# A change to a kernel

A Trainium2 kernel in raw Bass. Each change is traced through the code before it is run; then its result is given, and at the end why.

## The inputs

From the reference program:

~~~python
kernel_name = 'mk_gnn_preln_d4_gnn_r32_2ffb07'
~~~

The reference program's inputs, by name, type and shape:

~~~text
x: float32 [3125, 64]
src: int32 [103125]
dst: int32 [103125]
edge_type_16: int32 [103125]
edge_type_8: int32 [103125]
edge_weight1: float32 [103125, 1]
node_type_4: int32 [3125]
L0_gnn_weight: float32 [8, 64, 64]
L0_gnn_h_bias: float32 [64]
L0_gnn_loop_weight: float32 [64, 64]
L1_gnn_weight: float32 [16, 64, 64]
L2_gnn_weight1: float32 [64, 64]
L2_gnn_weight2: float32 [64, 64]
L3_gnn_Wk: float32 [4, 64, 64]
L3_gnn_Wq: float32 [4, 64, 64]
L3_gnn_Wv: float32 [4, 64, 64]
L3_gnn_Wa: float32 [4, 64, 64]
L3_gnn_rel_att: float32 [4, 8, 16, 16]
L3_gnn_rel_msg: float32 [4, 8, 16, 16]
L3_gnn_rel_pri: float32 [4, 8]
~~~

## The kernel

This version passes the check below. Parts that the changes do not touch are left out, as marked.

~~~python
from contextlib import ExitStack
import concourse.bass as bass
# ... lines 3 to 8 stand in the diff
ACT = mybir.ActivationFunctionType
AX_X = mybir.AxisListType.X
N = 3125
E = 103125
D = 64
NW = -(-N // P)
NP = NW * P
NB = NW + 1
EC = -(-E // P)
# ... lines 18 to 20 left out
T = 832
# ... lines 22 to 25 left out
G = 16
G3 = 8
AW = 68
WPB = 7
# ... lines 30 to 35 stand in the diff
EPS = 1e-5
FAR = 1.0e30
def acc_at(w):
    return (w // WPB) * BANK + (w % WPB) * AW
class Steps:
    def __init__(self, engine, sem):
        self.engine, self.sem, self.done, self.at, self.per = engine, sem, 0, None, 0
    def after(self, instruction):
        self.then(instruction)
        self.wait()
# ... lines 46 to 48 left out
    def wait(self, but=0):
        now = self.done - but if self.at is None else self.at * self.per + (self.done - but)
        self.engine.wait_ge(self.sem, now)
    def enter(self, index, per, first=0):
        self.at, self.per, self.entered = index, per, self.done
        self.done -= first * per
    def leave(self, turns, first=0):
        assert self.done + first * self.per - self.entered == self.per, (self.done, self.entered, self.per)
        self.at, self.done = None, self.entered + self.per * turns
class Group:
    def __init__(self, turn, half):
        self.turn, self.half, self.n = turn, half, turn * 2 + half
    def next(self):
        return Group(self.turn + self.half, 1 - self.half)
    def prev(self):
        return Group(self.turn - (1 - self.half), 1 - self.half)
    def second(self):
        return isinstance(self.n, int) and self.n == 1
def gnn_kernel(nc, x, src, dst, edge_type_16, edge_type_8, edge_weight1, node_type_4, w0, bias0,
# ... lines 68 to 74 stand in the diff
    with ExitStack() as ctx:
        def sb(name, shape, dt=F32):
            return ctx.enter_context(nc.sbuf_tensor(name, shape, dt))
        def sem(name):
            return ctx.enter_context(nc.semaphore(name))
        acc = ctx.enter_context(nc.psum_tensor("acc", [P, ACC_BANKS * BANK], F32))
        work = ctx.enter_context(nc.psum_tensor("work", [P, 4 * BANK], F32))
        def bank(i):
            return work[:, i * BANK:(i + 1) * BANK]
        ident = sb("ident", [P, P])
        identb = sb("identb", [P, P], BF16)
        before = sb("before", [P, P])
        ones = sb("ones", [P, P])
        iota = sb("iota", [P, T])
        iotab = sb("iotab", [P, P], BF16)
        part_i = sb("part_i", [P, 1], I32)
        part = sb("part", [P, 1])
        zeros = sb("zeros", [P, BANK], BF16)
        minus_far = sb("minus_far", [P, 1])
        half = sb("half", [P, 2])
        xs = sb("xs", [P, NW, D])
        hs = sb("hs", [P, NW, D])
# ... lines 97 to 102 stand in the diff
        local = sb("local", [P, T])
        weight = sb("weight", [P, T])
        winrow = sb("winrow", [P, T])
        acc_off = sb("acc_off", [P, T], I32)
        q_off = sb("q_off", [P, T], I32)
# ... lines 108 to 114 stand in the diff
        def cut(n, dt=F32):
            a = scratch[:, spos[0]:spos[0] + n]
            spos[0] += n
            assert spos[0] <= SCRATCH
            return a.bitcast(dt) if dt != F32 else a
        raw_src, raw_dst, raw_t16, raw_t8 = (cut(EC, I32) for _ in range(4))
# ... lines 121 to 123 left out
        win = cut(EC)
        isb = cut(EC)
# ... lines 126 to 128 left out
        pos_i = cut(EC, I32)
        recs_in = cut(EC * REC, I32).rearrange("p (c r) -> p c r", r=REC)
        far_edges = cut((T - EC) * REC, I32).rearrange("p (c r) -> p c r", r=REC)
        spos[0] = 0
        hT2 = cut(NP)
        typeT = cut(NP)
        hm = [cut(NP), cut(NP)]
        assert spos[0] <= SCRATCH
        types_i = hm[1].bitcast(I32)
        twice = hm[0].rearrange("p (w c) -> p w c", c=P)
        kvT = sb("kvT", [P, NP])
        q_parts = sb("q_parts", [P, 3, NW * D], BF16)
# ... lines 141 to 147 stand in the diff
        cur = sb("cur", [P, 2])
        small = sb("small", [P, 8])
        small_i = sb("small_i", [P, 2], I32)
# ... lines 151 to 157 stand in the diff
        wq_sb = sb("wq_sb", [P, 2, D])
# ... lines 159 to 161 left out
        pri = sb("pri", [D, R3])
# ... lines 163 to 174 stand in the diff
            return a.rearrange("p (g c) -> p g c", c=cols)
# ... lines 176 to 194 left out
        diff = [sb(f"diff{i}", [P, G3 * H]) for i in range(2)]
# ... lines 196 to 202 stand in the diff
        s_clear = sem("s_clear")
# ... lines 204 to 210 left out
        s_tiles = sem("s_tiles")
# ... lines 212 to 217 stand in the diff
        s_unpacked = sem("s_unpacked")
        s_sorted = sem("s_sorted")
        s_recs = [sem(f"s_recs{i}") for i in range(2)]
        s_clear3 = sem("s_clear3")
        s_weights3 = sem("s_weights3")
        s_types = sem("s_types")
        s_free3 = sem("s_free3")
# ... lines 225 to 230 left out
        class Layer:
            def __init__(self, n):
                self.norm = sem(f"l{n}_norm")
                if n != 2:
                    self.turned = sem(f"l{n}_turned")
# ... lines 236 to 248 stand in the diff
            def __init__(self, n):
                self.hots = sem(f"p{n}_hots")
# ... lines 251 to 254 left out
                self.scal = sem(f"p{n}_scal")
# ... lines 256 to 264 left out
        s_msg = sem("s_msg")
# ... lines 266 to 271 stand in the diff
        PAIRS = G3 // 2
        assert NG3 % 2 == 0
        TURNS = T // (2 * G)
# ... lines 275 to 280 stand in the diff
        s_comb, s_added = sem("s_comb"), sem("s_added")
        def store_table(sp, lay, table, width):
            rows = table.rearrange("(w p r) d -> w p (r d)", p=P, r=width // table.shape[1])
            for w in range(NW):
                sp.wait_ge(lay.taken[w % 2], w // 2 + 1)
                sp.dma_start(rows[w], piece(w, width)).then_inc(lay.stored[w % 4], 16)
# ... lines 287 to 290 left out
        def wait_stored(engine, lay):
            for i in range(4):
                engine.wait_ge(lay.stored[i], 16 * ((NW + 3 - i) // 4))
        def finish(sp):
            sp.wait_ge(s_final, 1)
            sp.dma_start(out[0:(NW - 1) * P, :].rearrange("(w p) d -> p w d", p=P), xs[:, 0:NW - 1, :]).then_inc(s_out, 16)
            sp.dma_start(out[(NW - 1) * P:N, :], xs[0:LASTN, NW - 1, :]).then_inc(s_out, 16)
            sp.wait_ge(s_out, 32)
        def load_group(sp, g):
            _, starts = nc.values_load_multi_w_load_instructions(
                start_i[0:1, bass.ds(g.n * G, G)], engines=[sp.engine], min_val=0, max_val=(T - 1) * P,
                skip_runtime_bounds_check_because="starts are sums of counts of edges")
# ... lines 303 to 308 stand in the diff
                for g in range(-(-NW // 4)):
                    n = min(4, NW - 4 * g) * P
                    act.wait_ge(L[0].turned, g + 1)
                    nc.scalar.activation(hT[0:D, g * 4 * P:g * 4 * P + n], bank(g % 2)[0:D, 0:n], ACT.Copy).then_inc(L[0].turned_sb, 1)
            if k == 3:
                for c in range(CHUNKS):
                    n = min(BANK, NP - c * BANK)
                    act.wait_ge(s_kvp, c + 1)
# ... lines 317 to 342 stand in the diff
                if w % 4 == 0 and w >= 8:
# ... lines 344 to 347 left out
        def node_pe(pe, k):
# ... lines 349 to 354 stand in the diff
                last = nc.tensor.matmul(acc[:, b * BANK:(b + 1) * BANK], identb[:, :], zeros[:, :], start=True, stop=False, skip_group_check=True)
            if k == 2:
                return
            pe.wait_ge(lay.norm, 1)
            turn_pe(pe, lay.turned, lay.turned_sb, D, lambda w: hs[:, w, :])
            wts = (w0_sb, w1_sb)[k]
            R = (R0, R1)[k]
            pe.wait_ge(s_weights, 16 * (5 + R0))
            for w in range(NW):
                pe.wait_ge(lay.turned_sb, w // 4 + 1)
                if w == 0:
# ... lines 366 to 403 stand in the diff
                if w % 4 == 0 and w >= 8:
# ... lines 405 to 418 left out
        def norm_dve(dve, steps, k):
            after = steps.after
            def wide(a):
# ... lines 422 to 448 left out
        def take_table(engine, lay, parity, width):
            for w in range(NW):
# ... lines 451 to 453 left out
                if w >= 4:
                    engine.wait_ge(lay.stored[w % 4], 16 * (w // 4))
                o = piece(w, width)
                i = work[:, w % 2 * 2 * BANK:w % 2 * 2 * BANK + width]
                if parity == 0:
                    nc.vector.tensor_copy(o, i).then_inc(lay.taken[0], 1)
                else:
# ... lines 461 to 518 stand in the diff
                a = acc[:, b * BANK:b * BANK + n * AW].rearrange("p (w c) -> p w c", c=AW)[:, :, 0:D]
                if k == 0:
                    ins = nc.vector.tensor_tensor(xs[:, ws, :], xs[:, ws, :], a, ALU.add)
                elif k == 1:
# ... lines 523 to 534 stand in the diff
                    nc.vector.tensor_copy(kvT[:, cols], bank(g % 2)[:, 0:cols.stop - cols.start]).then_inc(s_catT, 1)
                for g in range(-(-NW // 8)):
                    n = min(8, NW - 8 * g)
                    ws = slice(8 * g, 8 * g + n)
                    dve.wait_ge(s_comb, g + 1)
                    after(nc.vector.tensor_tensor(cs[:, ws, :], bank(2 + g % 2)[:, 0:n * D].rearrange("p (w d) -> p w d", d=D),
                                                  hist[:, 1, ws].unsqueeze(2).broadcast_to([P, n, D]), ALU.mult))
                    nc.vector.tensor_tensor(xs[:, ws, :], xs[:, ws, :], cs[:, ws, :], ALU.add).then_inc(s_added, 1)
                dve.wait_ge(s_added, -(-NW // 8))
        def types_dve(dve, steps, n):
            dve.wait_ge(s_types, 16 * n)
            steps.after(nc.vector.tensor_copy(typeT[:, 0:N], types_i[:, 0:N]))
            steps.after(nc.vector.memset(typeT[:, N:NP], -1.0))
        def read_falls(engine):
            _, (value,) = nc.values_load_multi_w_load_instructions(
                falls_i[0:1, 0:1], engines=[engine.engine], min_val=0, max_val=EC * P,
                skip_runtime_bounds_check_because="it is a count of edges")
            return value
        def scatter_records(pool):
            with pool.Fori(0, EC // (2 * RB)) as it:
                for h in range(2):
                    pool.wait_ge(s_recst, it * 2 + (h + 1))
# ... lines 557 to 562 left out
        def rel3_pe(pe):
            pe.wait_ge(s_weights3, 16 * W3)
            pe.wait_ge(L[1].taken[1], NW // 2)
            for r in range(R3):
                last = nc.tensor.transpose(bank(2)[0:D, r * D:(r + 1) * D], att[:, r, :], ident[0:D, 0:D])
            last.then_inc(s_attp, 1)
            pe.wait_ge(s_attT, 1)
            for r in range(R3):
                last = nc.tensor.matmul(bank(3)[0:D, r * D:(r + 1) * D], attT[:, r, :], attT[:, r, :], start=True, stop=True)
            last.then_inc(s_relp, 1)
# ... lines 573 to 739 left out
            def step(g, first=False, left=2):
                if not first:
                    spread(g.prev(), range(1), g.second())
                if g.half == 0:
                    offsets[:] = load_offsets(pe, q_off, g.next(), (NW - 1) * D, min(left, 2))
                if left > 0:
                    pick(g.next(), offsets[g.half * G3:], first)
                if not first:
                    spread(g.prev(), range(1, 2), g.second())
                pe.wait_ge(s_parts, g.n + 1)
                if not first:
                    pe.wait_ge(s_partsT, g.n)
                nc.tensor.transpose(bank(3).bitcast(BF16)[0:3 * G3 * H, 0:P], a_parts[:, :, :].rearrange("p s c -> p (s c)"), identb[:, :]).then_inc(s_partsp, 1)
                if left > 1:
                    turn(g.next().next(), False)
                if not first:
                    spread(g.prev(), range(2, PAIRS), g.second())
# ... lines 757 to 770 left out
            def step(g, first=False, left=2):
                act.wait_ge(P1.hotT, g.n + 1)
                if not (first or g.second()):
                    act.wait_ge(s_mx, g.n * PAIRS - PAIRS)
                nc.scalar.activation(far[g.half].rearrange("p g e -> p (g e)"), hotT[g.half].rearrange("p g e -> p (g e)"), ACT.Identity,
                                     bias=minus_far[:, :], scale=FAR).then_inc(s_farm, 1)
                act.wait_ge(s_partsp, g.n + 1)
                nc.scalar.activation(partsT[g.half][:, :], bank(3).bitcast(BF16)[0:3 * G3 * H, 0:P], ACT.Copy).then_inc(s_partsT, 1)
                if left > 1:
                    turn(g.next().next(), False)
# ... lines 781 to 847 left out
            def step(g, first=False, left=2):
                if left > 1:
                    front(g.next().next(), False)
                if left > 0:
                    difference(g.next())
                    weigh(g.next())
# ... lines 854 to 880 left out
            def step(g, first=False, left=2):
                if left > 0:
                    pick(g.next(), first)
                if left > 1:
                    turn(g.next().next(), False)
                if g.half == 0:
                    offsets[:] = load_offsets(pe, acc_off, g, acc_at(NW - 1), 2)
                pe.wait_ge(s_hot3, g.n + 1)
                pe.wait_ge(s_msg, g.n + 1)
                pe.sem_inc(pe_held, 1)
                for j in range(G3):
                    last = nc.tensor.matmul(acc[:, bass.ds(offsets[g.half * G3 + j], AW)], hot3[g.half][:, j, :], msg[g.half][:, j, :], start=False, stop=False, skip_group_check=True)
                last.then_inc(s_sum, 1)
# ... lines 894 to 918 left out
            def step(g, first=False, left=2):
                if left > 0:
                    exponential(g.next(), first)
                    widen(g.next(), first)
                if left > 1:
                    turn(g.next().next(), False)
# ... lines 925 to 969 left out
                skip_runtime_bounds_check_because="tiles' windows are below NW")
            return offsets
        def pipeline(engine, step, steps=None, per=0):
# ... lines 973 to 985 left out
        def _(sp):
# ... lines 987 to 998 left out
            with sp.Fori(1, TURNS) as it:
                for h in range(2):
                    sp.wait_ge(s_recs[h], it * (16 * G))
# ... lines 1002 to 1009 stand in the diff
            types()
            store_table(sp, L[3], table3, R3 * 2 * D)
            scores_sp(sp)
            sums_sp(sp)
            sp.wait_ge(s_free3, 2)
            types()
            finish(sp)
        @block.scalar
        def _(act):
            act.wait_ge(s_clear, 2)
            act.dma_start(xs[:, 0:NW - 1, :], x[0:(NW - 1) * P, :].rearrange("(w p) d -> p w d", p=P)).then_inc(s_nodes, 16)
            act.dma_start(xs[0:LASTN, NW - 1, :], x[(NW - 1) * P:N, :]).then_inc(s_nodes, 16)
            act.dma_start(w0_sb[0:D, :, :], w0.rearrange("r i o -> i r o")).then_inc(s_weights, 16)
            act.dma_start(w1_sb[0:D, :, :], w1.rearrange("r i o -> i r o")).then_inc(s_weights, 16)
# ... lines 1024 to 1029 left out
            for i in range(2):
                rows = slice(i * D, (i + 1) * D)
                for weights, o, cols in ((wk, wkv_sb, slice(0, D)), (wv, wkv_sb, slice(D, P)), (wq, wq_sb, slice(0, D)), (wa, wa_sb, slice(0, D))):
                    act.dma_start(o[rows, :, cols], weights.rearrange("(j i) r c -> i r j c", i=2)[i]).then_inc(s_weights3, 16)
            for h in range(H):
                rows = slice(h * HS, (h + 1) * HS)
# ... lines 1036 to 1043 left out
        def _(pool):
# ... lines 1045 to 1068 left out
            with pool.Else():
                pool.dma_start(records[0:EC * P, :].rearrange("(p c) r -> p (c r)", p=P), recs_in[:, :, :].rearrange("p c r -> p (c r)")).then_inc(s_copied, 16)
# ... lines 1071 to 1077 stand in the diff
        def _(pe):
            pe.wait_ge(s_const, 1)
            node_pe(pe, 0)
            for i in range(2):
                pe.wait_ge(L[0].taken[i], (NW + 1 - i) // 2)
# ... lines 1083 to 1085 left out
            nc.tensor.matmul(work[0:NB, BANK:BANK + 1], totals[:, 0:NB], ones[:, 0:1], start=True, stop=True).then_inc(s_off, 1)
            pe.wait_ge(s_cnt, 1)
# ... lines 1088 to 1105 stand in the diff
            sums_pe(pe)
            output3_pe(pe)
        @block.vector
        def _(dve):
            steps = Steps(dve, s_dve)
            dve.memset(raw_dst[:, LASTP:EC], NW * P).then_inc(s_dve, 1)
            dve.memset(raw_next[:, LASTP - 1:EC], NW * P).then_inc(s_dve, 1)
            for a in (raw_src, raw_t8, raw_t16):
                dve.memset(a[:, LASTP:EC], 0).then_inc(s_dve, 1)
            dve.memset(raw_w[:, LASTP:EC], 0.0).then_inc(s_dve, 1)
            dve.wait_ge(s_dve, 6)
# ... lines 1117 to 1136 stand in the diff
            after(nc.vector.tensor_scalar(half[:, 1:2], half[:, 0:1], 2.0, None, ALU.add))
# ... lines 1138 to 1148 left out
            nc.vector.scalar_tensor_tensor(recs_in[:, :, 0], raw_src, float(R0), raw_t8, ALU.mult, ALU.add)
# ... lines 1150 to 1164 stand in the diff
                for j in range(7):
                    steps.wait(but=min(j, 3))
                    steps.then(nc.vector.tensor_scalar((isb, cum, picked, pos)[j % 4], win, buckets[:, j:j + 1], None, ALU.is_equal, ALU.add,
                                                       accum_out=totals[:, bass.ds(i * 7 + j, 1)]))
# ... lines 1169 to 1189 left out
            for c in range(2):
                cols = slice(c * HALF_T, (c + 1) * HALF_T)
                nc.vector.tensor_copy(winrow[:, cols], work[:, c * BANK:c * BANK + HALF_T])
# ... lines 1193 to 1198 stand in the diff
                after(nc.vector.tensor_tensor(geq[:, :], geq[:, :], local[:, :], ALU.add))
# ... lines 1200 to 1203 left out
            with dve.If(read_falls(dve) > 0):
# ... lines 1205 to 1220 left out
                with dve.Fori(1, EC // (2 * RB)) as it:
                    for h in range(2):
# ... lines 1223 to 1225 left out
                        nc.vector.tensor_copy(stage_rec[h][:, :, :], recs_in[:, bass.ds(it * (2 * RB) + h * RB, RB), :]).then_inc(s_recst, 1)
            for k in range(3):
                if k > 0:
                    norm_dve(dve, steps, k)
                if k < 2:
                    table_dve(dve, steps, k)
                else:
# ... lines 1233 to 1239 stand in the diff
            maxima_dve(dve, steps)
# ... lines 1241 to 1261 left out
~~~

## The check

Each version is built for the chip and then run in the instruction-level simulator with its race detector on. The run must end, and the outputs must be finite and agree with the reference within bounds. A version can fail by a data race, a semaphore race, a deadlock, NaN or inf, wrong values, a read of memory that it has not written, or a refusal by the build. The simulator fills memory that was never written with NaN and refuses most reads of bytes that still belong to an earlier tile. The race detector takes semaphore waits and drains, with what follows from them, as order. Queue order serves between TensorE's matmuls and transposes, except in the row-tile case below; on another engine it does not order a compute instruction's write after an earlier compute instruction's read, whatever the distance. It also counts as data races, when nothing orders them, two engines on one PSUM bank and 32-partition quadrant, reads included; two matmuls from different row tiles of one tiling mode into one bank and quadrant; and two Pool instructions in which different Q7 cores both read or both write the same 16 partitions, the cores being counted from each operand's start partition. A wait on an engine's compute instruction covers its earlier compute instructions. Most reads of SBUF or PSUM bytes last written under another tensor's name are refused, padding included.

## Change 1, to the kernel above

~~~diff
--- before.py
+++ after.py
@@ -3,6 +3,7 @@
 from concourse import mybir
 P = 128
 F32 = mybir.dt.float32
+F16 = mybir.dt.float16
 BF16 = mybir.dt.bfloat16
 I32 = mybir.dt.int32
 ALU = mybir.AluOpType
@@ -30,6 +31,11 @@
 BANK = 512
 SCRATCH = 17 * T
 ACC_BANKS = -(-NW // WPB)
+SW = -(-NW // 2)
+AC = SW * P
+DW = D + 1
+WIDE = 8
+WB = 4
 R0, R1, R3 = 8, 16, 8
 NT = 4
 H, HS = 4, 16
@@ -68,7 +74,7 @@
                loop0, w1, w2a, w2b, wk, wq, wv, wa, rel_att, rel_msg, rel_pri, out):
     table0 = nc.dram_tensor("table0", [NP * R0, D], F32, kind="Internal").ap()
     table1 = nc.dram_tensor("table1", [NP * R1, D], F32, kind="Internal").ap()
-    table2 = nc.dram_tensor("table2", [NP, D], F32, kind="Internal").ap()
+    counts = nc.dram_tensor("counts", [2 * NW, P, AC], F32, kind="Internal").ap()
     table3 = nc.dram_tensor("table3", [NP * R3, 2 * D], F32, kind="Internal").ap()
     records = nc.dram_tensor("records", [T * P, REC], I32, kind="Internal").ap()
     messages = nc.dram_tensor("messages", [T // G3, P, G3 * D], F32, kind="Internal").ap()
@@ -97,6 +103,11 @@
         cs = sb("cs", [P, NW, D])
         stat = sb("stat", [P, 4, NW])
         hist = sb("hist", [P, 2, NW])
+        need = sb("need", [P, T], I32)
+        ends = sb("ends", [1, NB], I32)
+        iotas = sb("iotas", [P, AC], F16)
+        degp = sb("degp", [P, 2 * SW, NW])
+        junk = sb("junk", [P, P], BF16)
         recs = sb("recs", [P, T, REC], I32)
         row8 = sb("row8", [P, T], I32)
         row16 = sb("row16", [P, T], I32)
@@ -108,7 +119,7 @@
         start_i = sb("start_i", [P, T], I32)
         iota_i = q_off
         digits = sb("digits", [P, 4 * T])
-        src_lo, src_hi, dst_lo, dst_hi = (digits[:, i * T:(i + 1) * T] for i in range(4))
+        keep = [digits[:, i * AC:(i + 1) * AC] for i in range(2)]
         tile_max = digits
         scratch = sb("scratch", [P, SCRATCH])
         spos = [0]
@@ -141,7 +152,7 @@
         hT = kvT
         totals = sb("totals", [P, CB])
         buckets = sb("buckets", [P, 7])
-        hcount = sb("hcount", [P, 2 * NW])
+        srci = sb("srci", [P, G], I32)
         falls = sb("falls", [P, 1])
         falls_i = sb("falls_i", [1, 1], I32)
         offs = sb("offs", [P, NB])
@@ -151,7 +162,7 @@
         geq = sb("geq", [P, T])
         deltab = sb("deltab", [P, P])
         w0_sb = sb("w0_sb", [D + 1, R0, D])
-        w1_sb = sb("w1_sb", [D + 1, R1, D])
+        w1_sb = sb("w1_sb", [D, R1, D])
         loop_sb = sb("loop_sb", [D + 1, D])
         w2_sb = sb("w2_sb", [P, D])
         wkv_sb = sb("wkv_sb", [P, 2, P])
@@ -163,12 +174,15 @@
         att = sb("att", [D, R3, D])
         stage_row = [sb(f"stage_row{i}", [P, RB], I32) for i in range(2)]
         stage_rec = [sb(f"stage_rec{i}", [P, RB, REC], I32) for i in range(2)]
-        stage_f = [sb(f"stage_f{i}", [P, 4, G]) for i in range(2)]
+        stage_f = [sb(f"stage_f{i}", [P, 2, G]) for i in range(2)]
         spos[0] = 0
         hot = [cut(G * P).rearrange("p (g d) -> p g d", d=P) for i in range(2)]
         hotb = [cut(G * P // 2, BF16).rearrange("p (g d) -> p g d", d=P) for i in range(2)]
-        hot_hi = [cut(G * NW // 2, BF16).rearrange("p (g d) -> p g d", d=NW) for i in range(2)]
-        ring = cut(2 * G * AW).rearrange("p (h g c) -> p h g c", h=2, c=AW)
+        wide = [cut(AC // 2, BF16) for i in range(WIDE)]
+        ring = kvT[:, 0:2 * G * D].rearrange("p (h g c) -> p h g c", h=2, c=D)
+        spos[0] = NW * P
+        hext = cut(NW * DW).rearrange("p (w c) -> p w c", c=DW)
+        block_in = [cut(AC) for i in range(5)] + [kvT[:, 0:AC]]
         spos[0] = 0
         def tiles3(cols, dt=F32):
             a = cut(G3 * cols // (2 if dt == BF16 else 1), dt)
@@ -196,7 +210,7 @@
         den = sb("den", [P, NW, H])
         evac = [sb(f"evac{i}", [P, 2 * BANK]) for i in range(2)]
         s_dve, s_pool = sem("s_dve"), sem("s_pool")
-        pool_held, pe_held, dve_held, sp_held = (sem(f"{e}_held") for e in ("pool", "pe", "dve", "sp"))
+        pool_held, pe_held, dve_held, sp_held, act_held = (sem(f"{e}_held") for e in ("pool", "pe", "dve", "sp", "act"))
         s_edges = sem("s_edges")
         s_nodes = sem("s_nodes")
         s_weights = sem("s_weights")
@@ -212,6 +226,7 @@
         s_geq = sem("s_geq")
         s_win = sem("s_win")
         s_starts = sem("s_starts")
+        s_ends = sem("s_ends")
         s_far = sem("s_far")
         s_recst = sem("s_recst")
         s_recout = [sem(f"s_recout{i}") for i in range(2)]
@@ -236,13 +251,13 @@
                     self.turned_sb = sem(f"l{n}_turned_sb")
                     self.made = sem(f"l{n}_made")
                     self.taken = [sem(f"l{n}_taken{i}") for i in range(2)]
-                self.stored = [sem(f"l{n}_stored{i}") for i in range(1 if n == 2 else 4)]
-                self.staged = sem(f"l{n}_staged")
-                self.gathered = [sem(f"l{n}_gathered{i}") for i in range(2)]
-                if n < 3:
-                    self.scal = sem(f"l{n}_scal")
-                    self.hots = sem(f"l{n}_hots")
+                    self.stored = [sem(f"l{n}_stored{i}") for i in range(4)]
+                    self.staged = sem(f"l{n}_staged")
+                    self.gathered = [sem(f"l{n}_gathered{i}") for i in range(2)]
+                if n < 2:
+                    self.tile = sem(f"l{n}_tile")
                     self.summed = sem(f"l{n}_summed")
+                    self.flushed = sem(f"l{n}_flushed")
                 self.done = sem(f"l{n}_done")
         L = [Layer(n) for n in range(4)]
         class Loop3:
@@ -266,6 +281,7 @@
         s_hot3 = sem("s_hot3")
         s_sum = sem("s_sum")
         HALF_T = T // 2
+        ENDS = 3 * BANK + HALF_T
         W3 = 8 + 3 * H
         CHUNKS = -(-NP // BANK)
         NG3 = T // G3
@@ -275,6 +291,11 @@
         s_final, s_out = sem("s_final"), sem("s_out")
         s_var, s_std = sem("s_var"), sem("s_std")
         s_deg, s_degroot = sem("s_deg"), sem("s_degroot")
+        s_block = [sem(f"s_block{i}") for i in range(len(block_in))]
+        s_block_used = sem("s_block_used")
+        s_scal, s_hots, s_wides, s_weighed = sem("s_scal"), sem("s_hots"), sem("s_wides"), sem("s_weighed")
+        s_counts, s_degrees = sem("s_counts"), sem("s_degrees")
+        s_kept = [sem(f"s_kept{i}") for i in range(2)]
         s_taken_acc = sem("s_taken_acc")
         s_identb = sem("s_identb")
         s_cat, s_catp, s_catT = sem("s_cat"), sem("s_catp"), sem("s_catT")
@@ -303,6 +324,16 @@
             for k in range(G):
                 sp.dma_start(recs[:, bass.ds(g.n * G + k, 1), :].rearrange("p o r -> p (o r)"),
                              records[bass.ds(starts[k], P), :]).then_inc(s_recs[g.half], 16)
+        def load_blocks(sp):
+            sp.wait_ge(L[1].done, 1)
+            for i in range(2):
+                sp.wait_ge(s_kept[i], 2 * 16 * ((NW + 1 - i) // 2))
+            nb = len(block_in)
+            for n in range(2 * NW):
+                if n >= nb:
+                    sp.wait_ge(s_block_used, n - nb + 1)
+                cols = (SW, NW - SW)[n % 2] * P
+                sp.dma_start(block_in[n % nb][:, 0:cols], counts[n][:, 0:cols]).then_inc(s_block[n % nb], 16)
         def node_act(act, k):
             roots_act(act, k)
             if k == 0:
@@ -317,26 +348,53 @@
                     nc.scalar.activation(kvT[:, c * BANK:c * BANK + n], bank(2 + c % 2)[:, 0:n], ACT.Copy).then_inc(s_kv, 1)
             if k != 2:
                 take_table(act, L[k], 1, (R0 * D, R1 * D, 0, R3 * 2 * D)[k])
+            if k < 2:
+                counts_act(act, k)
+        def counts_act(act, k):
+            lay = L[k]
+            act.sem_inc(lay.flushed, 1)
+            n_win = (SW, NW - SW)[k]
+            act.wait_ge(s_ends, 1)
+            for w in range(NW):
+                to = keep[w % 2]
+                _, (end,) = nc.values_load_multi_w_load_instructions(
+                    ends[0:1, w:w + 1], engines=[act.engine], min_val=WIDE, max_val=T + WIDE,
+                    skip_runtime_bounds_check_because="ends are counts of tiles, and WIDE")
+                if w >= 2 or k > 0:
+                    act.wait_ge(s_kept[w % 2], 16 * (w // 2 + k * ((NW + 1 - w % 2) // 2)))
+                act.wait_ge(lay.tile, end)
+                act.sem_inc(act_held, 1)
+                for b in range(-(-n_win // 4)):
+                    n = min(4, n_win - 4 * b) * P
+                    last = nc.scalar.activation(to[:, b * BANK:b * BANK + n], bank(b)[:, 0:n], ACT.Copy)
+                last.then_inc(s_counts, 1)
+                act.wait_ge(s_counts, k * NW + w + 1)
+                for b in range(-(-n_win // 4)):
+                    n = min(4, n_win - 4 * b) * P
+                    last = nc.scalar.activation(bank(b)[:, 0:n], zeros[:, 0:n], ACT.Copy)
+                last.then_inc(lay.flushed, 1)
+                act.dma_start(counts[2 * w + k][:, 0:n_win * P], to[:, 0:n_win * P]).then_inc(s_kept[w % 2], 16)
+                for j in range(n_win):
+                    last = nc.scalar.activation(junk[:, :], to[:, j * P:(j + 1) * P], ACT.Copy, accum_out=degp[:, k * SW + j, w:w + 1])
+                    last.then_inc(s_degrees, 1)
+                    act.wait_ge(s_degrees, k * SW * NW + w * n_win + j + 1)
         def roots_act(act, k):
             act.wait_ge(s_var, k + 1)
             nc.scalar.activation(stat[:, 2, :], stat[:, 1, :], ACT.Sqrt).then_inc(s_std, 1)
             if k == 2:
-                act.wait_ge(s_deg, 1)
-                nc.scalar.activation(stat[:, 3, :], hist[:, 0, :], ACT.Sqrt).then_inc(s_degroot, 1)
-                nc.scalar.activation(stat[:, 2, :], hist[:, 1, :], ACT.Sqrt).then_inc(s_degroot, 1)
+                for i in range(2):
+                    act.wait_ge(s_deg, i + 1)
+                    nc.scalar.activation(stat[:, 3 - i, :], hist[:, i, :], ACT.Sqrt).then_inc(s_degroot, 1)
         def gather_rows(pool, k):
             lay = L[k]
-            table = (table0, table1, table2)[k]
-            if k == 2:
-                pool.wait_ge(lay.stored[0], 16)
-            else:
-                wait_stored(pool, lay)
+            table = (table0, table1)[k]
+            wait_stored(pool, lay)
             with pool.Fori(0, TURNS) as it:
                 for h in range(2):
                     pool.wait_ge(lay.staged, it * 2 + (h + 1))
                     pool.sem_inc(pool_held, 1)
                     for j in range(G):
-                        pool.indirect_dma_start(ring[:, h, j, 0:D], None, table,
+                        pool.indirect_dma_start(ring[:, h, j, :], None, table,
                                                 bass.IndirectOffsetOnAxis(stage_row[h][:, j:j + 1], 0)).then_inc(lay.gathered[h], 16)
         def turn_pe(pe, turned, turned_sb, n_rows, source):
             for w in range(NW):
@@ -349,6 +407,7 @@
             lay = L[k]
             if k > 0:
                 pe.wait_ge(s_taken_acc, k)
+                pe.wait_ge(L[k - 1].flushed, NW + 1)
             else:
                 pe.wait_ge(s_identb, 1)
             for b in range(ACC_BANKS):
@@ -366,38 +425,66 @@
                     pe.wait_ge(lay.turned_sb, -(-NW // 4))
                 if w >= 2:
                     pe.wait_ge(lay.taken[w % 2], w // 2)
-                lhsT = hT[0:D + 1, w * P:(w + 1) * P]
+                rows = slice(0, D + 1 - k)
+                lhsT = hT[rows, w * P:(w + 1) * P]
                 for c in range(R * D // BANK):
-                    last = nc.tensor.matmul(bank((w % 2) * 2 + c), lhsT, wts[:, c * 8:(c + 1) * 8, :].rearrange("i r o -> i (r o)"), start=True, stop=True)
+                    last = nc.tensor.matmul(bank((w % 2) * 2 + c), lhsT, wts[rows, c * 8:(c + 1) * 8, :].rearrange("i r o -> i (r o)"), start=True, stop=True)
                 last.then_inc(lay.made, 1)
                 if k == 0:
                     nc.tensor.matmul(acc[:, acc_at(w):acc_at(w) + D], lhsT, loop_sb[:, :], start=False, stop=False, skip_group_check=True)
         def edge_pe(pe, k):
             lay = L[k]
-            pe.sem_inc(lay.summed, 2)
-            if k < 2:
-                pe.wait_ge(lay.taken[0], (NW + 1) // 2)
-                nc.tensor.matmul(work[:, 0:BANK], identb[:, :], zeros[:, :], start=True, stop=False, skip_group_check=True)
+            n_win = (SW, NW - SW)[k]
+            first = k * 2 * TURNS
+            pe.sem_inc(lay.summed, 1)
+            for i in range(2):
+                pe.wait_ge(lay.taken[i], (NW + 1 - i) // 2)
+            for b in range(4):
+                last = nc.tensor.matmul(bank(b), identb[:, :], zeros[:, :], start=True, stop=False, skip_group_check=True)
+            last.then_inc(lay.tile, WIDE)
             with pe.Fori(0, TURNS) as it:
                 for h in range(2):
                     at = it * (2 * G) + h * G
+                    _, needs = nc.values_load_multi_w_load_instructions(
+                        need[0:1, bass.ds(at, G)], engines=[pe.engine], min_val=1, max_val=NW,
+                        skip_runtime_bounds_check_because="tiles' windows are below NW")
+                    pe.wait_ge(s_hots, it * 2 + (first + h + 1))
+                    pe.sem_inc(pe_held, 1)
+                    for j in range(G):
+                        if j % WB == 0:
+                            pe.wait_ge(s_wides, it * (2 * G // WB) + ((first + h) * G + j) // WB + 1)
+                            pe.sem_inc(pe_held, 1)
+                        pe.wait_ge(lay.flushed, needs[j])
+                        pe.sem_inc(pe_held, 1)
+                        for s in range(n_win):
+                            last = nc.tensor.matmul(bank(s // 4)[:, s % 4 * P:(s % 4 + 1) * P], wide[(h * G + j) % WIDE][:, s * P:(s + 1) * P], hotb[h][:, j, :],
+                                                    start=False, stop=False, skip_group_check=True)
+                        last.then_inc(lay.tile, 1)
                     _, offs_ = nc.values_load_multi_w_load_instructions(
                         acc_off[0:1, bass.ds(at, G)], engines=[pe.engine], min_val=0, max_val=acc_at(NW - 1),
                         skip_runtime_bounds_check_because="tiles' windows are below NW")
-                    pe.wait_ge(lay.hots, it * 2 + (h + 1))
-                    pe.sem_inc(pe_held, 1)
-                    pe.wait_ge(lay.gathered[h], (it + 1) * (16 * G))
+                    pe.wait_ge(s_weighed, it * 2 + (first + h + 1))
                     pe.sem_inc(pe_held, 1)
                     for j in range(G):
-                        last = nc.tensor.matmul(acc[:, bass.ds(offs_[j], D)], hot[h][:, j, :], ring[:, h, j, 0:D],
+                        last = nc.tensor.matmul(acc[:, bass.ds(offs_[j], D)], hot[h][:, j, :], ring[:, h, j, :],
                                                 start=False, stop=False, skip_group_check=True)
-                        if k < 2:
-                            last = nc.tensor.matmul(work[:, k * NW:(k + 1) * NW], hotb[h][:, j, :], hot_hi[h][:, j, :],
-                                                    start=False, stop=False, skip_group_check=True)
                     last.then_inc(lay.summed, 1)
+            stop_acc(lay)
+        def stop_acc(lay):
             for b in range(ACC_BANKS):
                 last = nc.tensor.matmul(acc[:, b * BANK:b * BANK + 1], identb[:, :], zeros[:, 0:1], start=False, stop=True, skip_group_check=True)
             last.then_inc(lay.done, 1)
+        def dense_pe(pe):
+            pe.wait_ge(L[2].norm, 1)
+            nb = len(block_in)
+            for n in range(2 * NW):
+                w, i = n // 2, n % 2
+                pe.wait_ge(s_block[n % nb], 16 * (n // nb + 1))
+                for j in range((SW, NW - SW)[i]):
+                    last = nc.tensor.matmul(acc[:, acc_at(w):acc_at(w) + DW], block_in[n % nb][:, j * P:(j + 1) * P], hext[:, i * SW + j, :],
+                                            start=False, stop=False, skip_group_check=True)
+                last.then_inc(s_block_used, 1)
+            stop_acc(L[2])
         def combine_pe(pe):
             pe.wait_ge(s_cat, 1)
             for w in range(NW):
@@ -461,58 +548,69 @@
                     nc.scalar.activation(o, i, ACT.Copy).then_inc(lay.taken[w % 2], 1)
         def degrees_dve(dve, steps):
             after = steps.after
-            after(nc.vector.tensor_scalar(hist[:, :, :].rearrange("p a w -> p (a w)"), hcount[:, :], 1.0, None, ALU.max))
+            dve.wait_ge(s_degrees, NW * NW)
+            after(nc.vector.tensor_reduce(hist[:, 0, :], degp[:, 0:NW, :], AX_X, ALU.add))
+            after(nc.vector.tensor_scalar(hist[:, 0, :], hist[:, 0, :], 1.0, None, ALU.max))
             dve.sem_inc(s_deg, 1)
-            dve.wait_ge(s_degroot, 2)
+            dve.wait_ge(s_degroot, 1)
             after(nc.vector.reciprocal(hist[:, 0, :], stat[:, 3, :]))
-            after(nc.vector.reciprocal(hist[:, 1, :], stat[:, 2, :]))
+            nc.vector.memset(hext[:, :, D:DW], 1.0)
             after(nc.vector.tensor_tensor(hs[:, :, :], hs[:, :, :], hist[:, 0, :].unsqueeze(2).broadcast_to([P, NW, D]), ALU.mult))
-            after(nc.vector.tensor_scalar(row16[:, :], row8[:, :], 3, None, ALU.arith_shift_right))
+            after(nc.vector.tensor_copy(hext[:, :, 0:D], hs[:, :, :]))
             dve.sem_inc(L[2].norm, 1)
         def edge_dve(dve, steps, k):
             lay = L[k]
-            rows = (row8, row16, row16)[k]
-            with dve.Fori(0, TURNS) as it:
-                for h in range(2):
-                    at = it * (2 * G) + h * G
-                    dve.wait_ge(lay.summed, it * 2 + (h + 1))
+            first = k * 2 * TURNS
+            rows = (row8, row16)[k]
+            def stage(g):
+                ts = bass.ds(g.n * G, G)
+                dve.wait_ge(lay.summed, g.n)
+                dve.sem_inc(dve_held, 1)
+                if k == 0:
+                    dve.wait_ge(s_recs[g.half], (g.turn + 1) * (16 * G))
                     dve.sem_inc(dve_held, 1)
-                    if k == 0:
-                        dve.wait_ge(s_recs[h], (it + 1) * (16 * G))
+                    nc.vector.tensor_copy(row8[:, ts], recs[:, ts, 0])
+                    nc.vector.tensor_copy(row16[:, ts], recs[:, ts, 1])
+                    nc.vector.tensor_copy(weight[:, ts], recs[:, ts, 2].bitcast(F32))
+                    nc.vector.scalar_tensor_tensor(local[:, ts], winrow[:, ts], -float(P), recs[:, ts, 3], ALU.mult, ALU.add).then_inc(s_unpacked, 1)
+                    dve.wait_ge(s_unpacked, g.n + 1)
+                    dve.sem_inc(dve_held, 1)
+                nc.vector.tensor_copy(stage_row[g.half][:, 0:G], rows[:, ts]).then_inc(lay.staged, 1)
+            def step(g, left=1):
+                ts = bass.ds(g.n * G, G)
+                nc.vector.tensor_scalar(srci[:, :], row16[:, ts], 4, None, ALU.arith_shift_right).then_inc(s_scal, 1)
+                nc.vector.tensor_tensor(hotb[g.half][:, :, :], iotab[:, :].unsqueeze(1).broadcast_to([P, G, P]),
+                                        local[:, ts].unsqueeze(2).broadcast_to([P, G, P]), ALU.is_equal).then_inc(s_scal, 1)
+                dve.wait_ge(s_scal, g.n * 3 + (first * 3 + 2))
+                dve.sem_inc(dve_held, 1)
+                nc.vector.tensor_copy(hot[g.half][:, :, :], hotb[g.half][:, :, :]).then_inc(s_hots, 1)
+                nc.vector.tensor_scalar(stage_f[g.half][:, 0, :], srci[:, :], -float(k * AC), None, ALU.add).then_inc(s_scal, 1)
+                dve.wait_ge(s_scal, g.n * 3 + (first * 3 + 3))
+                dve.sem_inc(dve_held, 1)
+                for j in range(G):
+                    if j % WB == 0:
+                        dve.wait_ge(lay.tile, g.n * G + j + WB)
                         dve.sem_inc(dve_held, 1)
-                        ts = bass.ds(at, G)
-                        nc.vector.tensor_copy(row8[:, ts], recs[:, ts, 0])
-                        nc.vector.tensor_copy(row16[:, ts], recs[:, ts, 1])
-                        nc.vector.tensor_copy(weight[:, ts], recs[:, ts, 2].bitcast(F32))
-                        nc.vector.scalar_tensor_tensor(local[:, ts], winrow[:, ts], -float(P), recs[:, ts, 3], ALU.mult, ALU.add).then_inc(s_unpacked, 1)
-                        dve.wait_ge(s_unpacked, it * 2 + (h + 1))
-                        dve.sem_inc(dve_held, 1)
-                    nc.vector.tensor_copy(stage_row[h][:, 0:G], rows[:, bass.ds(at, G)]).then_inc(lay.staged, 1)
-                    if k < 2:
-                        nc.vector.tensor_copy(stage_f[h][:, 1, :], weight[:, bass.ds(at, G)])
-                        nc.vector.tensor_copy(stage_f[h][:, 2, :], (src_lo, dst_lo)[k][:, bass.ds(at, G)])
-                        nc.vector.tensor_copy(stage_f[h][:, 3, :], (src_hi, dst_hi)[k][:, bass.ds(at, G)])
-                    nc.vector.tensor_copy(stage_f[h][:, 0, :], local[:, bass.ds(at, G)]).then_inc(lay.scal, 1)
-                    dve.wait_ge(lay.scal, it * 2 + (h + 1))
-                    for j in range(G):
-                        if k < 2:
-                            last = nc.vector.tensor_scalar(hot[h][:, j, :], iota[:, 0:P], stage_f[h][:, 0, j:j + 1],
-                                                           stage_f[h][:, 1, j:j + 1], ALU.is_equal, ALU.mult)
-                            last = nc.vector.tensor_scalar(hotb[h][:, j, :], iotab[:, :], stage_f[h][:, 2, j:j + 1], None, ALU.is_equal)
-                        else:
-                            last = nc.vector.tensor_scalar(hot[h][:, j, :], iota[:, 0:P], stage_f[h][:, 0, j:j + 1], None, ALU.is_equal)
-                    if k < 2:
-                        last = nc.vector.tensor_tensor(hot_hi[h][:, :, :], iota[:, 0:NW].unsqueeze(1).broadcast_to([P, G, NW]),
-                                                       stage_f[h][:, 3, :].unsqueeze(2).broadcast_to([P, G, NW]), ALU.is_equal)
-                    last.then_inc(lay.hots, 1)
+                    if j == G // 2 and left:
+                        stage(g.next())
+                    last = nc.vector.tensor_scalar(wide[(g.half * G + j) % WIDE], iotas[:, :], stage_f[g.half][:, 0, j:j + 1], None, ALU.is_equal)
+                    if j % WB == WB - 1:
+                        last.then_inc(s_wides, 1)
+                dve.wait_ge(lay.gathered[g.half], (g.turn + 1) * (16 * G))
+                dve.sem_inc(dve_held, 1)
+                nc.vector.tensor_tensor(ring[:, g.half, :, :], ring[:, g.half, :, :], weight[:, ts].unsqueeze(2).broadcast_to([P, G, D]), ALU.mult).then_inc(s_weighed, 1)
+            stage(Group(0, 0))
+            with dve.Fori(0, TURNS - 1) as it:
+                step(Group(it, 0))
+                step(Group(it, 1))
+            step(Group(TURNS - 1, 0))
+            step(Group(TURNS - 1, 1), left=0)
             dve.wait_ge(lay.done, 1)
         def update_dve(dve, steps, k):
             after = steps.after
             lay = L[k]
-            if k == 0:
-                nc.vector.tensor_copy(hcount[:, 0:NW], work[:, 0:NW])
-            if k == 1:
-                nc.vector.tensor_copy(hcount[:, NW:2 * NW], work[:, NW:2 * NW])
+            if k == 2:
+                dve.wait_ge(lay.done, 1)
             for b in range(ACC_BANKS):
                 n = min(WPB, NW - WPB * b)
                 ws = slice(WPB * b, WPB * b + n)
@@ -523,12 +621,16 @@
                     ins = nc.vector.scalar_tensor_tensor(xs[:, ws, :], a, 0.0, xs[:, ws, :], ALU.max, ALU.add)
                 else:
                     nc.vector.tensor_tensor(cat[:, ws, D:P], a, hs[:, ws, :], ALU.mult)
+                    nc.vector.tensor_scalar(hist[:, 1, ws], acc[:, b * BANK:b * BANK + n * AW].rearrange("p (w c) -> p w c", c=AW)[:, :, D], 1.0, None, ALU.max)
                     ins = nc.vector.tensor_copy(cat[:, ws, 0:D], a)
                 after(ins)
             dve.sem_inc(s_taken_acc, 1)
             if k == 2:
                 dve.sem_inc(s_cat, 1)
+                dve.sem_inc(s_deg, 1)
                 types_dve(dve, steps, 1)
+                dve.wait_ge(s_degroot, 2)
+                after(nc.vector.reciprocal(hist[:, 1, :], stat[:, 2, :]))
                 for g in range(-(-NW // 4)):
                     cols = slice(g * 4 * P, min(4 * g + 4, NW) * P)
                     dve.wait_ge(s_catp, g + 1)
@@ -1002,8 +1104,7 @@
                     sp.sem_inc(sp_held, 1)
                     load_group(sp, Group(it, h))
             store_table(sp, L[1], table1, R1 * D)
-            sp.wait_ge(L[2].norm, 1)
-            sp.dma_start(table2.rearrange("(w p) d -> p w d", p=P), hs[:, :, :]).then_inc(L[2].stored[0], 16)
+            load_blocks(sp)
             def types():
                 sp.dma_start(types_i[:, 0:N], node_type_4.partition_broadcast(P)).then_inc(s_types, 16)
             sp.wait_ge(s_free3, 1)
@@ -1071,7 +1172,7 @@
                 pool.wait_ge(s_copied, 16)
             pool.wait_ge(s_far, 16)
             pool.sem_inc(s_sorted, 1)
-            for k in range(3):
+            for k in range(2):
                 gather_rows(pool, k)
             scores_pool(pool)
         @block.tensor
@@ -1088,18 +1189,20 @@
             nc.tensor.matmul(work[:, 2 * BANK:2 * BANK + NB], small[0:NB, 0:1].broadcast_to([NB, P]), before[0:NB, 0:NB], start=True, stop=True)
             nc.tensor.matmul(work[0:NB, 3 * BANK:3 * BANK + 1], before[0:NB, 0:NB], small[0:NB, 1:2], start=True, stop=True).then_inc(s_tiles, 1)
             pe.wait_ge(s_geq, 1)
+            nc.tensor.matmul(work[0:1, ENDS:ENDS + NB], small[0:NB, 2:3], ident[0:NB, 0:NB], start=True, stop=True)
             for c in range(2):
                 cols = slice(c * HALF_T, (c + 1) * HALF_T)
                 nc.tensor.matmul(work[:, c * BANK:c * BANK + HALF_T], deltab[0:NW, 0:P], geq[0:NW, cols], start=True, stop=True)
                 last = nc.tensor.matmul(work[:, (2 + c) * BANK:(2 + c) * BANK + HALF_T], small[0:NW, 4:5].broadcast_to([NW, P]), geq[0:NW, cols], start=True, stop=True)
             last.then_inc(s_win, 1)
             pe.wait_ge(s_starts, 2)
-            for k in range(3):
+            for k in range(2):
                 if k > 0:
                     node_pe(pe, k)
-                if k == 2:
-                    rel3_pe(pe)
                 edge_pe(pe, k)
+            node_pe(pe, 2)
+            rel3_pe(pe)
+            dense_pe(pe)
             combine_pe(pe)
             node3_pe(pe)
             scores_pe(pe)
@@ -1117,20 +1220,17 @@
             dve.sem_inc(s_clear, 1)
             dve.memset(xs[:, NW - 1, :], 0.0).then_inc(s_dve, 1)
             dve.memset(loop_sb[D:D + 1, :], 0.0).then_inc(s_dve, 1)
-            dve.memset(w1_sb[D:D + 1, :, :], 0.0).then_inc(s_dve, 1)
             dve.memset(hT[D:D + 1, :], 1.0).then_inc(s_dve, 1)
-            dve.memset(src_hi[:, EC:T], -1.0).then_inc(s_dve, 1)
-            dve.memset(src_lo[:, EC:T], 0.0).then_inc(s_dve, 1)
-            dve.memset(dst_hi[:, EC:T], -1.0).then_inc(s_dve, 1)
-            dve.memset(dst_lo[:, EC:T], 0.0).then_inc(s_dve, 1)
-            dve.wait_ge(s_dve, 14)
+            dve.wait_ge(s_dve, 9)
             dve.sem_inc(s_clear, 1)
-            steps.done = 14
+            steps.done = 9
             after = steps.after
             dve.wait_ge(s_const, 1)
             after(nc.vector.tensor_copy(iota[:, :], iota_i[:, :]))
             after(nc.vector.tensor_copy(part[:, :], part_i[:, :]))
             after(nc.vector.tensor_copy(iotab[:, :], iota[:, 0:P]))
+            after(nc.vector.tensor_copy(iotas[:, 0:T], iota[:, :]))
+            after(nc.vector.tensor_scalar(iotas[:, T:AC], iota[:, 0:AC - T], float(T), None, ALU.add))
             after(nc.vector.tensor_copy(identb[:, :], ident[:, :]))
             after(nc.vector.memset(minus_far[:, :], -FAR))
             after(nc.vector.tensor_scalar(half[:, 0:1], part[:, :], float(D), None, ALU.is_ge))
@@ -1150,15 +1250,6 @@
             nc.vector.scalar_tensor_tensor(recs_in[:, :, 1], raw_src, float(R1), raw_t16, ALU.mult, ALU.add)
             nc.vector.tensor_copy(recs_in[:, :, 2].bitcast(F32), raw_w)
             after(nc.vector.tensor_copy(recs_in[:, :, 3], raw_dst))
-            after(nc.vector.tensor_copy(dst_hi[:, 0:EC], win))
-            after(nc.vector.tensor_scalar(pos_i, raw_dst, P - 1, None, ALU.bitwise_and))
-            after(nc.vector.tensor_copy(dst_lo[:, 0:EC], pos_i))
-            after(nc.vector.tensor_scalar(pos_i, raw_src, P - 1, None, ALU.bitwise_and))
-            after(nc.vector.tensor_copy(src_lo[:, 0:EC], pos_i))
-            after(nc.vector.tensor_scalar(pos_i, raw_src, 7, None, ALU.arith_shift_right))
-            after(nc.vector.tensor_copy(src_hi[:, 0:EC], pos_i))
-            after(nc.vector.tensor_scalar(isb, win, float(NW), 1000.0, ALU.is_equal, ALU.mult))
-            after(nc.vector.tensor_tensor(src_hi[:, 0:EC], src_hi[:, 0:EC], isb, ALU.add))
             with dve.Fori(0, CB // 7) as i:
                 steps.enter(i, 8)
                 after(nc.vector.tensor_copy(buckets[:, :], iota[:, bass.ds(i * 7, 7)]))
@@ -1193,6 +1284,10 @@
                 after(nc.vector.scalar_tensor_tensor(geq[:, cols], iota[:, cols], float(P), work[:, (2 + c) * BANK:(2 + c) * BANK + HALF_T], ALU.mult, ALU.add))
             after(nc.vector.tensor_copy(start_i[:, :], geq[:, :]))
             dve.sem_inc(s_starts, 1)
+            nc.vector.tensor_scalar(ends[:, 0:NW - 1], work[0:1, ENDS:ENDS + NW - 1], float(WIDE), None, ALU.add)
+            nc.vector.memset(ends[:, NW - 1:NB], T + WIDE)
+            after(nc.vector.tensor_scalar(need[:, :], winrow[:, :], 1.0, None, ALU.add))
+            dve.sem_inc(s_ends, 1)
             after(nc.vector.tensor_scalar(geq[:, :], winrow[:, :], float(AW), None, ALU.mult))
             for b in range(1, ACC_BANKS):
                 after(nc.vector.tensor_scalar(local[:, :], winrow[:, :], float(WPB * b), float(BANK - WPB * AW), ALU.is_ge, ALU.mult))
@@ -1233,7 +1328,8 @@
                     degrees_dve(dve, steps)
                     dve.sem_inc(s_free3, 1)
                     rel3_dve(dve, steps)
-                edge_dve(dve, steps, k)
+                if k < 2:
+                    edge_dve(dve, steps, k)
                 update_dve(dve, steps, k)
             node3_dve(dve, steps)
             scores_dve(dve, steps)
~~~

### Trace

1. Inventory of the diff, in order.
   - Constants: F16; SW=13, AC=1664, DW=65, WIDE=8, WB=4.
   - DRAM: `table2` becomes `counts`.
   - SBUF added: `need`, `ends`, `iotas`, `degp`, `junk`, `srci`. `digits` becomes `keep`; `hcount` goes; `w1_sb` loses row D.
   - Scratch: `hot_hi` goes, `wide` comes, `ring` moves to kvT, and `hext` and `block_in` are cut.
   - Semaphores: tile, flushed, `s_block`, `s_block_used`, `s_scal`, `s_hots`, `s_wides`, `s_weighed`, `s_counts`, `s_degrees`, `s_kept`, `s_ends`, `act_held`.
   - SP: `load_blocks` replaces the table2 store.
   - ACT: `counts_act`; the degree roots are split.
   - Pool: two gathers instead of three.
   - PE: new `edge_pe`, `dense_pe`, ENDS matmul.
   - DVE: new edge loop, degrees and update; the digit set-up is removed.

2. Scratch map. SCRATCH=17*832=14144. Loop part: hot 0..4096, hotb ..6144, wide 8*832 ..12800, which fits. Dense part: `spos[0] = NW * P` is 3200; hext takes 1625 (..4825); five block buffers of 1664 start at 4825, 6489, 8153, 9817 and 11481, ending at 13145. The sixth is kvT[0:1664]. All fit.

3. Ring in kvT, which is also hT. Could layer 0's gathers destroy row D, needed by layer 1? `rows = slice(0, D + 1 - k)` gives 64 rows at k=1, so row 64 is unused there. Layer 1's gathers start after `wait_stored`, hence after the table matmuls that read hT.

4. Edge loop, DVE. `stage(g)` waits `summed >= g.n`. PE adds 1 up front, so g.n=2 means group 0 is summed, and its half may be reused. Middle group 25: 25 means groups 0..23, the last user of half 1 being 23. Last group 51 likewise waits for 49. Both hots and stage_f of that half had their readers before that increment. `srci` is read by the instruction carrying the third `s_scal`, waited at 3n+3, before the next overwrite.

5. Wide ring. DVE waits `lay.tile >= g.n * G + j + WB`, with tile starting at 8 after the clearing matmuls. For m=0: 4. For m=8: 12, so tiles 0..3 are finished and slots 0..3 are free. For m=828: 832, so tiles up to 823 are finished. PE's `s_wides` index for k=1 adds 52*16/4=208, equal to the 832/4 batches of layer 0. At j=8 DVE waits for group n-1 to be summed, whose weighed increment came one step before: no cycle.

6. Flush protocol. PE waits `flushed >= winrow+1`; ACT adds 1, then one per window, reaching 26. ACT waits `tile >= end+8`. Window 0 needs 1; window 24 needs 25, after 24 flushes. ACT reads all banks, waits `s_counts`, then writes zeros. ScalarE writes do not change the written bits per the Trainium skill's PSUM page, and the clearing matmul had set them over 128 rows and 512 columns, so later matmuls add onto zero. PE and ACT never share a bank unordered, provided `small[:, 2]` holds inclusive tile ends; the lines that fill it are left out.

7. ENDS is 3*512+416=1952, ending at 1978, below 2048. It shares bank 3 with the 416 columns of c=1; both are complete single matmuls. DVE reads after `s_win`, and PE clears the banks after `s_starts` 2. `need` and `ends` are written before `s_ends`, with the `after(need)` wait covering the two before it.

8. Counts DMA. For w>=2, `s_kept` is waited at 16*(w//2) for the same parity: one DMA in flight per semaphore. k=1, w=0 waits 16*13; w=1 waits 16*12. `load_blocks` waits 416 and 384, the full totals. `s_degrees` totals 13*25+12*25=625=NW*NW, as DVE waits. `keep` needs 3328 columns, exactly 4T.

9. Values. fp16 holds 0..1663 exactly. `row16 >> 4` is the source. Padding has dst 3200, so local is at least 128 and the one-hot is zero. The count block is [source, destination], so as lhsT against hext it gives the sum per destination; column 64 gives in-degree, inside AW=68. `degp` sums give out-degree. `then_inc(lay.tile, WIDE)` puts 8 on a matmul; the skill says compute semaphores go by 1, and whether the builder accepts 8 is not shown. The up-front `sem_inc(…, 2)` of the old code was a sequencer operation, so it proves nothing here.

10. Degree roots. ACT's i=0 writes stat 3 from hist 0; i=1 waits `s_deg` 2, given by `update_dve` after its last `after(ins)`. DVE waits `s_degroot` 2 before overwriting hist 1. ACT blocks in `roots_act(2)` meanwhile; the printed path to `L[2].done` (SP, PE, DVE) does not need it.

11. End of `load_blocks` on SP. Block n waits `s_block_used >= n-5`. n=6 waits 1; n=25 waits 20; n=49 waits 44. So when SP leaves, only blocks 0..43 are known to be consumed; 44..49 may still be landing or unread. Next: `sp.wait_ge(s_free3, 1)` and then `types()`, a DMA into `types_i[:, 0:N]`. Is that memory free?

12. `types_i = hm[1].bitcast(I32)`. The cuts from 0 are hT2 0..3200, typeT ..6400, hm[0] ..9600, hm[1] 9600..12800. The types DMA writes 9600..12725 on all 128 partitions. Blocks 44, 45, 46 use n%6 = 2, 3, 4: columns 8153..9817, 9817..11481 and 11481..13145. All three overlap it.

13. Does `s_free3` close this? Its first increment is `dve.sem_inc(s_free3, 1)`, directly after `degrees_dve` and before `rel3_dve` and `update_dve`. It follows `L[2].norm`, the very signal that lets `dense_pe` begin, so it says nothing about dense reads. SP never waits `L[2].done` or `s_block_used` 50. In the old code the edge buffers ended at 6144+400+2176=8720, below 9600, so the early signal was sufficient there; it no longer is.

14. Hence the types DMA write is unordered against PE's reads of blocks 44..46, and for these blocks also against the SP DMAs that fill them: the DMA page says DMAs through one engine are not ordered without the completion semaphore, and SP waits none of `s_block`. Every schedule leaves this unordered, even if the bytes happen to land late.

15. Other places. kvT as block 5 is filled after `L[1].done`, which covers ring's readers. `types_dve` runs after `L[2].done`, so its typeT writes are behind dense reads. SBUF growth is about 9 KiB, and the total cannot be formed from the printed lines.

16. Ranking. Remaining build risks are the increment of 8 and space, neither supported by a printed refusal. The edge pipeline closes. The certain fault is `types()` overwriting `block_in[2..4]` on the strength of `s_free3` 1. The forecast is a data race report at the SP types DMA against the dense blocks.

Verdict before the run: it fails with a data race (chance of passing: 6 in 100).

### Result

The version failed with a data race.

~~~text
RaceCondition: Single-core race (core 0)
WRITE(scratch) without proper synchronization with prior op WRITE(scratch) that updates s_block2 to 128, but this WRITE only waited on s_block2 >= 112. Both are SDMA packets (numbered per (queue, engine) ring, over the whole run, in the order their producers registered them): prior is packets on HWDGE queue of SP (qSPDynamicHW) engines 0,1,2,3,4,5,6,7,8,9,10,11,12,13,14,15 (#938 on engine 0); current is packets on HWDGE queue of SP (qSPDynamicHW) engines 0,1,2,3,4,5,6,7,8,9,10,11,12,13,14,15 (#944 on engine 0): same ring (engine 0), but no packet from #938 up to (not including) #944 carries DM [cut]
Prior Instruction I-982 :  SP DMACopy wait:S[s_block_used]>=39 out=[dt.float32@scratch_set+8153:[[14144, 128], [1, 1664]]] in=[dt.float32@counts_set+9371648:[[1664, 128], [1, 1664]]] queue=qSPDynamicHW mode=Copy oob_is_err=True cce_op=AluOpType.bypass single_packet=False ant_dge_precooked=True  update:S[s_block2]+=16
Current Instruction I-994 :  SP DMACopy wait:S[s_free3]>=1 out=[dt.int32@scratch_set+9600:[[14144, 128], [1, 3125]]] in=[dt.int32@in_node_type_4_dram_set:[[0, 128], [1, 3125]]] queue=qSPDynamicHW mode=Copy oob_is_err=True cce_op=AluOpType.bypass single_packet=False ant_dge_precooked=True  update:S[s_types]+=16
~~~

## Trying a fix

Steps 11 to 14 found this. I-982 is block 44: it waits s_block_used 39, fills column 8153, raises s_block2 to 128. I-994 is types() at 9600, behind s_free3 alone. SP must first wait until dense_pe has counted all 2 * NW blocks, which covers landings and reads.

~~~diff
--- before.py
+++ after.py
@@ -335,4 +335,5 @@
                 cols = (SW, NW - SW)[n % 2] * P
                 sp.dma_start(block_in[n % nb][:, 0:cols], counts[n][:, 0:cols]).then_inc(s_block[n % nb], 16)
+            sp.wait_ge(s_block_used, 2 * NW)
         def node_act(act, k):
             roots_act(act, k)
~~~

PE waits s_block before reading each block, then its last matmul raises s_block_used; 50 is the full count, so landings and reads all precede types(). No deadlock arises: dense_pe needs only L[2].norm, the blocks and rel3_pe, while types_dve comes after L[2].done. The remaining risk is a later fault hidden by the first, in update_dve or the dense values; the recounted waits there close, so passing is likely. Chance of passing: 85 in 100.

The patched version ran through, but was refused by a rule of the check.

~~~text
loaded_wait: it waits on a semaphore against a value that is loaded from memory and that nothing bounds; a chip waits for ever on a negative one: load it with value_load(min_val=, max_val=), which asserts them, or wait against max(value, 0): ['Activation_tmp_load_ends_1235', 'Activation_tmp_load_ends_1276', 'Activation_tmp_load_ends_1317', 'Activation_tmp_load_ends_1359', 'Activation_tmp_load_ends_1401', 'Activation_tmp_load_ends_1443', '
~~~

### A second try, on top of the first

The first fault is gone: the version ran through, and a rule that the race hid now refuses it. The printed names, whose list is cut, are ACT's loads of ends in counts_act. Each feeds act.wait_ge(lay.tile, end), but skip_runtime_bounds_check_because leaves min_val=WIDE and max_val=T + WIDE only declared. A negative value would make a chip wait for ever. The change made edge_pe do the same: need is loaded with min_val=1, max_val=NW and the check skipped, then pe.wait_ge(lay.flushed, needs[j]). No other printed wait takes a loaded value; load_group, read_falls and acc_off feed addresses or a branch. The repair can have both declared ranges asserted. Dropping the skip argument at these two loads likely does so, and keeps the per-window protocol.

~~~diff
--- before.py
+++ after.py
@@ -360,6 +360,5 @@
                 to = keep[w % 2]
                 _, (end,) = nc.values_load_multi_w_load_instructions(
-                    ends[0:1, w:w + 1], engines=[act.engine], min_val=WIDE, max_val=T + WIDE,
-                    skip_runtime_bounds_check_because="ends are counts of tiles, and WIDE")
+                    ends[0:1, w:w + 1], engines=[act.engine], min_val=WIDE, max_val=T + WIDE)
                 if w >= 2 or k > 0:
                     act.wait_ge(s_kept[w % 2], 16 * (w // 2 + k * ((NW + 1 - w % 2) // 2)))
@@ -448,6 +447,5 @@
                     at = it * (2 * G) + h * G
                     _, needs = nc.values_load_multi_w_load_instructions(
-                        need[0:1, bass.ds(at, G)], engines=[pe.engine], min_val=1, max_val=NW,
-                        skip_runtime_bounds_check_because="tiles' windows are below NW")
+                        need[0:1, bass.ds(at, G)], engines=[pe.engine], min_val=1, max_val=NW)
                     pe.wait_ge(s_hots, it * 2 + (first + h + 1))
                     pe.sem_inc(pe_held, 1)
~~~

With the skip gone, both loads should assert their ranges. The values fit: need is winrow + 1, from 1 to 25, and ends run from WIDE to T + WIDE, since the last is set so. The risk lies in the builder: the assertions may want extra registers beside the 16 needs on PE, or the argument's absence may not mean a check. The order of waits stays as it ran, so passing is more likely than not. Chance of passing: 71 in 100.

The patched version passed the check.

The run confirms both patches together; no chip ran them. They cure both faults and keep the change's design. `2 * NW` is more order than the overlap needs: 47 covers block 46, and blocks 47 to 49 miss `types_i`. The first try leaves out `node_pe(pe, 2)`, which comes before `dense_pe`; its waits on `s_taken_acc` and `L[1].flushed` are met before `L[2].norm` is raised, so they add no deadlock. The second patch changes no value and no order of waits; it adds the assertion that the rule asks for. That the values fit the declared ranges rests on left-out lines that fill `small[:, 2]`, `geq` and `deltab`. The printed lines do not show what the loader asserts.

## Why change 1 failed

Two DMA writes to the same bytes are ordered by the first one's completion semaphore, not by a shared queue or ring; the Trainium skill's DMA page states this. Before the change the early `s_free3` was enough, because the edge buffers did not reach `types_i`.

On a chip the harm is real: PE may read node types as counts, or a late block can overwrite types (not run).

The second rule is the check's own: a wait against a value loaded from memory needs something that bounds the value, such as asserted bounds or a floor at 0, since a negative value makes a chip wait for ever. A declared `min_val` whose check is skipped asserts nothing. Before the change the printed edge loops waited against loop arithmetic, and their loaded values served as addresses.

The trace in hindsight. Steps 11 to 14 decided the race, and they hold. Step 6 followed the waits on `end` and `winrow+1` by value, but did not ask whether their bounds were asserted. Step 16 therefore left the second refusal out of its risks.

The flush protocol of step 6 rested on left-out lines for `small[:, 2]`. The patched version passed, so the build accepts the increment of `WIDE` on a matmul and the space left uncounted in step 15, and the simulator found no fault in that protocol or in the dense stage. None of this says anything of a chip.

To carry over. When a change adds DMA-filled buffers to shared scratch, recut the overlap with every later user and check that its release semaphore is raised after the last loads and reads of the buffers that overlap it, not merely when the new phase may start. When it adds a wait against a value loaded from memory, check that something bounds the value, for example that the load asserts its bounds, or that the wait is against `max(value, 0)`.
